# A change to a kernel

A Trainium2 kernel in raw Bass. Each change is traced through the code before it is run; then its result is given, and at the end why.

## The inputs

From the reference program:

~~~python
kernel_name = 'mk_gps_d2_gnn_r16_c71a63'
~~~

The reference program's inputs, by name, type and shape:

~~~text
x: float32 [625, 512]
src: int32 [20000]
dst: int32 [20000]
edge_weight: float32 [20000]
L0_gnn_weight: float32 [512, 512]
L0_mix_Wq: float32 [512, 512]
L0_mix_bq: float32 [512]
L0_mix_Wk: float32 [512, 512]
L0_mix_bk: float32 [512]
L0_mix_Wv: float32 [512, 512]
L0_mix_bv: float32 [512]
L0_mix_Wp: float32 [512, 512]
L0_mix_bp: float32 [512]
L0_ffn_ln1_g: float32 [512]
L0_ffn_ln1_b: float32 [512]
L0_ffn_Wq: float32 [512, 512]
L0_ffn_bq: float32 [512]
L0_ffn_Wk: float32 [512, 512]
L0_ffn_bk: float32 [512]
L0_ffn_Wv: float32 [512, 512]
L0_ffn_bv: float32 [512]
L0_ffn_Wo: float32 [512, 512]
L0_ffn_bo: float32 [512]
L0_ffn_gate_W: float32 [512, 8]
L0_ffn_gate_b: float32 [8]
L0_ffn_W1: float32 [8, 512, 2048]
L0_ffn_b1: float32 [8, 2048]
L0_ffn_W2: float32 [8, 2048, 512]
L0_ffn_b2: float32 [8, 512]
L1_gnn_Wq: float32 [2, 512, 512]
L1_gnn_bq: float32 [2, 512]
L1_gnn_Wk: float32 [2, 512, 512]
L1_gnn_Wv: float32 [2, 512, 512]
L1_gnn_Wo: float32 [2, 512, 512]
L1_gnn_bo: float32 [2, 512]
L1_gnn_W1: float32 [2, 128, 512]
L1_gnn_b1: float32 [2, 128]
L1_gnn_W2: float32 [2, 512, 128]
L1_gnn_b2: float32 [2, 512]
L1_gnn_g1: float32 [2, 512]
L1_gnn_beta1: float32 [2, 512]
L1_gnn_g2: float32 [2, 512]
L1_gnn_beta2: float32 [2, 512]
L1_gnn_ln_g: float32 [512]
L1_gnn_ln_b: float32 [512]
L1_mix_qkv_weight: float32 [1536, 512]
L1_mix_proj_weight: float32 [512, 512]
L1_mix_proj_bias: float32 [512]
L1_ffn_Wg: float32 [512, 8]
L1_ffn_W1: float32 [8, 512, 128]
L1_ffn_b1: float32 [8, 128]
L1_ffn_W2: float32 [8, 128, 512]
L1_ffn_b2: float32 [8, 512]
~~~

## The kernel

This version passes the check below. Parts that the changes do not touch are left out, as marked.

~~~python
from contextlib import ExitStack
import concourse.bass as bass
from concourse import mybir
F32 = mybir.dt.float32
BF16 = mybir.dt.bfloat16
FP16 = mybir.dt.float16
I32 = mybir.dt.int32
U32 = mybir.dt.uint32
ALU = mybir.AluOpType
ACT = mybir.ActivationFunctionType
AX = mybir.AxisListType.X
N = 625
D = 512
P = 128
KC = D // P
NC = 5
NP = N // NC
EDGES = 20000
ET = EDGES // NP
GT = 4
EG = ET // GT
EX = 8
FF = 2048
FC = FF // P
TT = 64
MAXT = (N + EX * (TT - 1)) // TT
KT = -(-N // TT)
F1 = 128
HD = 64
PAIRS = D // (2 * HD)
ASCALE = HD ** -0.5
HALF = [(0, 313), (313, 312)]
WIDE = [(0, 512), (512, 113)]
WMIN = 64
NO_EDGE = 1.0e30
EPS = 1e-5
COLS = {}
# ... lines 38 to 44 left out
NCOL = _n
ROWS = {n: i for i, n in enumerate(
    ["mix_bk", "mix_bv", "mix_bp", "ffn_bv", "ffn_bo", "ln1_g", "ln1_b", "ln_g", "ln_b", "proj_b"])}
RING = [("gnnW", "hp"), ("mixWq", "mq"), ("mixWk", "mk"), ("mixWv", "mv"), ("mixWp", "mp"), ("ffnWo", "ao"),
        ("gnnWo0", "wo0"), ("m1k", "nk"), ("gnnWo1", "wo1"), ("m1v", "nv"), ("m1q", "nq"), ("m1p", "np")]
STAGES = [
# ... lines 51 to 60 left out
UNIT = []
FIRST = {}
COUNT = {s: k for s, k, _ in STAGES}
# ... lines 64 to 66 left out
def freed_count(engine, unit):
    return sum(e == engine for e in UNIT[:unit + 1])
def build(nc, ins, out):
    ctx = ExitStack()
    with ctx:
        def sem(name):
            return ctx.enter_context(nc.semaphore(name))
        def sb(name, shape, dt=F32):
            return ctx.enter_context(nc.sbuf_tensor(name, shape, dt))
        xres = sb("xres", [NP, NC, D])
        cnt_adj = sb("cnt_adj", [NP, NC, N])
        ident = sb("ident", [P, P])
# ... lines 79 to 81 left out
        onesf = sb("onesf", [P, P])
# ... lines 83 to 93 left out
        AR = 8192 + 30901
        arena = sb("arena", [P, AR])
        def at(off, p, *dims):
            n = 1
            for d in dims:
                n *= d
            v = arena[0:p, off:off + n]
            if len(dims) == 2:
                return v.rearrange("p (a b) -> p a b", b=dims[1])
            if len(dims) == 3:
                return v.rearrange("p (a b c) -> p a b c", b=dims[1], c=dims[2])
            return v
# ... lines 106 to 111 left out
        T1, T2, T3 = [at(o_T + i * KC * N, P, KC, N) for i in range(3)]
# ... lines 113 to 116 left out
        WT = at(o_T + KC * N, NP, NC, N)
        oa = [o_A]
        def take(p, *dims, dt=F32):
            n = 1
            for d in dims:
                n *= d
            w = n if dt in (F32, I32) else (n + 1) // 2
            v = arena[0:p, oa[0]:oa[0] + w]
            oa[0] += w
            assert oa[0] <= o_M
            if dt != F32:
                v = v.bitcast(dt)[:, 0:n]
            if len(dims) == 2:
                return v.rearrange("p (a b) -> p a b", b=dims[1])
            if len(dims) == 3:
                return v.rearrange("p (a b c) -> p a b c", b=dims[1], c=dims[2])
            return v
        srci, dsti = take(NP, ET, dt=I32), take(NP, ET, dt=I32)
        wgt = take(NP, ET)
        srcf, dstf, dstr = take(NP, ET), take(NP, ET), take(NP, NC, ET)
        wpart, wrest = take(NP, 3, ET), take(NP, 2, ET)
        wbf = take(NP, ET, dt=BF16)
        ind, ind2 = take(NP, NC, ET), take(NP, NC, ET)
        iota_src, iota_dst = take(NP, N + 1, dt=FP16), take(NP, NP + 1, dt=BF16)
        one_dst, one_src = take(NP, GT, 4, P, dt=BF16), take(NP, GT, N + 1, dt=BF16)
        zero_bf = take(NP, P, dt=BF16)
        zero_rows_sb = take(TT, D)
        iota_g = take(1, 2, EG)
        g_cnt, g_a, g_b = [take(1, NC, EG) for i in range(3)]
        g_lo, g_hi, g_n = [take(1, NC) for i in range(3)]
        oa[0] = o_A
        aw = take(P, 3, KC, P)
        qt, kt = take(P, N), take(P, N)
        vv = take(NP, NC, P)
        Pr = take(NP, 2, N)
        diag = take(NP, 2, NP)
        PT = take(NP, 2 * NC, 2 * NP)
        oa[0] = o_A
        fm = take(P, 4, D)
        bd = take(P, KC, 132)
        mz = take(NP, 2, 8)
        hid = at(o_A, P, N)
        GN = at(o_A + 3000, NP, NC, D)
        EW1 = [at(0, P, KC, FF), at(o_ring + 8192, P, KC, FF)]
        EW2 = [at(o_ring, P, FC, D), at(o_ring + 16384, P, FC, D)]
        o_E = o_ring + 3 * 8192
        xs = at(o_E, TT, D)
        xsT = at(o_E + 1024, P, KC, TT)
# ... lines 165 to 174 left out
        PB = take(P, 2, N)
        hb = take(P, 4, 320)
        h1T = at(o_T + KC * N, P, EX, N)
        psum = ctx.enter_context(nc.psum_tensor("psum", [P, 8 * 512], F32))
        def bank(b, p, w, off=0):
            return psum[0:p, 512 * b + off:512 * b + off + w]
        xs_dram = nc.dram_tensor("token_rows", [(MAXT + 2) * TT, D], F32, kind="Internal").ap()
        ys_dram = nc.dram_tensor("expert_rows", [MAXT * TT, D], F32, kind="Internal").ap()
# ... lines 183 to 191 left out
        hot_ready = [sem(f"hot_ready{c}") for c in range(NC)]
        hot_free = [sem(f"hot_free{c}") for c in range(NC)]
        hot_plain = [sem(f"hot_plain{c}") for c in range(NC)]
        hot_scaled = [sem(f"hot_scaled{c}") for c in range(NC)]
        adj_full, adj_out = sem("adj_full"), sem("adj_out")
        fm_min, fm_exp = sem("fm_min"), sem("fm_exp")
        bd_zero = sem("bd_zero")
        mask_ready, nbq_ready = sem("mask_ready"), sem("nbq_ready")
        A = []
        for a in range(3):
            A.append({n: sem(f"att{a}_{n}") for n in (
                "wqk", "wv", "q", "k", "v", "qc", "kc", "vc", "score", "max", "exp", "sum", "prob", "pT", "pTc",
                "av", "ctx")})
        gates_ready, slots_ready, scattered, zero_rows = (
            sem("gates_ready"), sem("slots_ready"), sem("scattered"), sem("zero_rows"))
        gathered = [sem(f"gathered{c}") for c in range(NC)]
        M = {n: sem(f"moe_{n}") for n in (
            "first0", "first1", "second0", "second1", "xs", "xsT", "xsTa", "h", "hs", "hT", "ha", "y", "yv",
            "st", "done")}
        p_top, pb_l = sem("p_top"), sem("pb_l")
        gl_in, gl_out = sem("gl_in"), sem("gl_out")
        h_in, h_g = sem("h_in"), sem("h_g")
        l1w, b2w = sem("l1w"), sem("b2w")
        x_done, stored = sem("x_done"), sem("stored")
        def full(eng, stage, i):
            eng.wait_ge(unit_full, FIRST[stage] + i % COUNT[stage] + 1)
        def stage_out(eng, stage, upto=None):
            last = FIRST[stage] + (COUNT[stage] if upto is None else upto) - 1
            for e, s in (("a", freed_a), ("v", freed_v)):
                if e in UNIT[FIRST[stage]:last + 1]:
                    eng.wait_ge(s, freed_count(e, last))
        def unit_bank(stage, i):
            return (FIRST[stage] + i) % 8
        def out_sem(stage, i):
            return freed_a if UNIT[FIRST[stage] + i] == "a" else freed_v
# ... lines 227 to 231 left out
        def _(sp):
            sp.dma_start(srci, ins["src"]).then_inc(ld_edges, 16)
            sp.dma_start(dsti, ins["dst"]).then_inc(ld_edges, 16)
            sp.dma_start(wgt, ins["edge_w"]).then_inc(ld_edges, 16)
            sp.dma_start(xres[:], ins["x"]).then_inc(ld_x, 16)
# ... lines 237 to 245 left out
            def ring_load(n):
                full(sp, RING[n - 2][1], -1)
                sp.dma_start(ring[n % 2], ins[RING[n][0]]).then_inc(ld_ring[n % 2], 16)
            def attention_loads(a, name, between=lambda: None):
                s = A[a]
                def load(i):
                    sp.dma_start(aw[:, 0:2], ins[name][i][:, 0:2]).then_inc(s["wqk"], 16)
                    sp.dma_start(aw[:, 2:3], ins[name][i][:, 2:3]).then_inc(s["wv"], 16)
                load(0)
                between()
                with sp.Fori(0, PAIRS - 1) as i:
                    sp.wait_ge(s["k"], i + 1)
                    sp.wait_ge(s["v"], i + 1)
                    load(i + 1)
# ... lines 260 to 265 left out
            def first_weights(buf, expert):
                sp.dma_start(EW1[buf], ins["moeW1"][expert]).then_inc(M[f"first{buf}"], 16)
            def second_weights(buf, expert):
                sp.dma_start(EW2[buf], ins["moeW2"][expert]).then_inc(M[f"second{buf}"], 16)
                for q in range(2):
                    sp.dma_start(eb2[buf][q * TT:(q + 1) * TT, :],
                                 ins["moe_b2"][expert, q * (D // 2):(q + 1) * (D // 2)].partition_broadcast(TT)
                                 ).then_inc(M[f"second{buf}"], 16)
# ... lines 274 to 289 left out
            def ff_loads(l):
                sp.dma_start(ffW1[:], ins[f"ffW1_{l}"]).then_inc(ld_ff, 16)
                sp.dma_start(ffW2[:], ins[f"ffW2_{l}"]).then_inc(ld_ff, 16)
            def later_loads():
                for n in range(6, 8):
                    ring_load(n)
                ff_loads(0)
                sp.dma_start(l1W1, ins["l1W1"]).then_inc(l1w, 16)
                sp.dma_start(l1W2, ins["l1W2"]).then_inc(l1w, 16)
# ... lines 299 to 312 left out
        def _(pool):
            pool.iota(iota_src[:, 0:N], [[1, N]], base=0, channel_multiplier=0,
                      allow_small_or_imprecise_dtypes=True).then_inc(consts, 1)
            pool.iota(iota_dst[:, 0:NP], [[1, NP]], base=0, channel_multiplier=0,
                      allow_small_or_imprecise_dtypes=True).then_inc(consts, 1)
            pool.iota(iota_g[:, 0, :], [[1, EG]], base=1, channel_multiplier=0,
                      allow_small_or_imprecise_dtypes=True).then_inc(consts, 1)
            pool.iota(iota_g[:, 1, :], [[-1, EG]], base=EG, channel_multiplier=0,
                      allow_small_or_imprecise_dtypes=True).then_inc(consts, 1)
            pool.memset(onesf[:], 1.0).then_inc(consts, 1)
            pool.memset(zero_bf, 0.0).then_inc(consts, 1)
            pool.memset(twos[:], 2.0).then_inc(consts, 1)
            pool.memset(ident[:], 0.0).then_inc(consts, 1)
            pool.memset(zero_rows_sb, 0.0).then_inc(consts, 1)
            pool.memset(gateW[:, KC * EX:], 0.0).then_inc(consts, 1)
# ... lines 328 to 343 left out
            for c in range(NC):
                pool.indirect_dma_start(
                    out=xs_dram, out_offset=bass.IndirectOffsetOnAxis(ap=idx[:, c:c + 1], axis=0),
                    in_=N3[:, c, :], in_offset=None).then_inc(scattered, 16)
            pool.wait_ge(scattered, 16 * NC)
            pool.dma_start(xs, xs_dram[0:TT, :]).then_inc(M["xs"], 16)
# ... lines 350 to 352 left out
            with pool.Fori(0, total_tiles) as g:
                pool.wait_ge(M["xsT"], g + 2)
                pool.dma_start(xs, xs_dram[bass.ds((g + 2) * TT, TT), :]).then_inc(M["xs"], 16)
                pool.wait_ge(M["yv"], g + 2)
                for q in range(2):
# ... lines 358 to 361 left out
            pool.wait_ge(M["yv"], total_tiles + 1)
            pool.nop().then_inc(M["done"], 1)
            for c in range(NC):
                pool.indirect_dma_start(
                    out=yg[:, c, :], out_offset=None, in_=ys_dram,
                    in_offset=bass.IndirectOffsetOnAxis(ap=idx[:, c:c + 1], axis=0)).then_inc(gathered[c], 16)
            stage_out(pool, "ffb1")
            pool.memset(bd[:, :, :], 0.0).then_inc(bd_zero, 1)
        @block.tensor
        def _(pe):
            def take_bank(stage, i):
                n = FIRST[stage] + i
                if n >= 8:
                    e = UNIT[n - 8]
                    pe.wait_ge(freed_a if e == "a" else freed_v, freed_count(e, n - 8))
                return n % 8
            def rows_to_cols(stage, src, ready):
                for c in range(NC):
                    ready(c)
                    b = take_bank(stage, c)
                    for k in range(KC):
                        mm = pe.transpose(bank(b, P, NP, NP * k), src[:, c, k * P:(k + 1) * P], ident[0:NP, 0:NP])
                    mm.then_inc(unit_full, 1)
            def ring_ready(n):
                pe.wait_ge(ld_ring[n % 2], 16 * (n // 2 + 1))
            def product_rows(stage, srcT, n):
                ring_ready(n)
                for c in range(NC):
                    b = take_bank(stage, c)
                    for k in range(KC):
                        mm = pe.matmul(bank(b, NP, D), srcT[:, k, c * NP:(c + 1) * NP], ring[n % 2][:, k, :],
                                       start=(k == 0), stop=(k == KC - 1))
                    mm.then_inc(unit_full, 1)
            def product_cols(stage, srcT, n):
                ring_ready(n)
                for m in range(KC):
                    for h, (o, w) in enumerate(HALF):
                        b = take_bank(stage, 2 * m + h)
                        for k in range(KC):
                            mm = pe.matmul(bank(b, P, w), ring[n % 2][:, k, m * P:(m + 1) * P],
                                           srcT[:, k, o:o + w], start=(k == 0), stop=(k == KC - 1))
                        mm.then_inc(unit_full, 1)
            pe.wait_ge(consts, 13)
            pe.wait_ge(chunk_ind, 1)
            for h in range(2):
                pe.matmul(bank(h, 1, 400), onesf[0:NP, 0:1],
                          ind2.rearrange("p c t -> p (c t)")[:, 400 * h:400 * h + 400],
                          start=True, stop=True).then_inc(range_full, 1)
            pe.wait_ge(range_ready, 1)
            for c in range(NC):
# ... lines 412 to 456 left out
            def key_values(stage, kr, vr):
                for m in range(KC):
                    b = take_bank(stage, m)
                    for c in range(NC):
                        pe.matmul(bank(b, P, P), kr[:, c, m * P:(m + 1) * P], vr[:, c, m * P:(m + 1) * P],
                                  start=(c == 0), stop=(c == NC - 1))
                    for c in range(NC):
                        mm = pe.matmul(bank(b, P, WMIN, P), kr[:, c, m * P:(m + 1) * P], onesf[0:NP, 0:WMIN],
                                       start=(c == 0), stop=(c == NC - 1))
                    mm.then_inc(unit_full, 1)
            def query_products(stage, qT, w):
                for c in range(NC):
                    for h in range(2):
                        b = take_bank(stage, 2 * c + h)
                        for m in (2 * h, 2 * h + 1):
                            mm = pe.matmul(bank(b, NP, w, w * (m % 2)), qT[:, m, c * NP:(c + 1) * NP],
                                           bd[:, m, 0:w], start=True, stop=True)
                        mm.then_inc(unit_full, 1)
# ... lines 475 to 485 left out
            def attention(a, srcT):
                s = A[a]
                pe.nop().then_inc(s["ctx"], 1)
                def projection(w, i):
                    for h, (o, n) in enumerate(WIDE):
                        for k in range(KC):
                            mm = pe.matmul(bank(2 * w + h, P, n), aw[:, w, k, :], srcT[:, k, o:o + n],
                                           start=(k == 0), stop=(k == KC - 1))
                    mm.then_inc(s["qk"[w]], 1)
                def scores(i, t):
                    c, hh = divmod(t, 2)
                    if t < 2:
                        pe.wait_ge(s["qc"], i + 1)
                        pe.wait_ge(s["kc"], i + 1)
                    else:
                        pe.wait_ge(s["exp"], i * 10 + t - 1)
                    for h, (o, n) in enumerate(WIDE):
                        mm = pe.matmul(bank(2 * (t % 2) + h, NP, n), qt[hh * HD:(hh + 1) * HD, c * NP:(c + 1) * NP],
                                       kt[hh * HD:(hh + 1) * HD, o:o + n], start=True, stop=True)
                    mm.then_inc(s["score"], 1)
                def values(i):
                    pe.wait_ge(s["wv"], i * 16 + 16)
                    for c in range(NC):
                        for k in range(KC):
                            mm = pe.matmul(bank(4, NP, P, P * c), srcT[:, k, c * NP:(c + 1) * NP], aw[:, 2, k, :],
                                           start=(k == 0), stop=(k == KC - 1))
                    mm.then_inc(s["v"], 1)
                def turned(i, t):
                    c, hh = divmod(t, 2)
                    pe.wait_ge(s["prob"], i * 10 + t + 1)
                    if t == 0:
                        pe.wait_ge(s["vc"], i + 1)
                    for j in range(NC):
                        b, o = (4 + hh, NP * j) if j < 4 else (6, NP * hh)
                        mm = pe.matmul(bank(b, NP, NP, o), Pr[:, t % 2, j * NP:(j + 1) * NP], diag[:, t % 2, :],
                                       start=True, stop=True)
                    mm.then_inc(s["pT"], 1)
                def context(i, c):
                    pe.wait_ge(s["pTc"], i * 15 + 3 * c + 3)
                    pe.wait_ge(s["ctx"], i * 5 + c + 1)
                    for j in range(NC):
                        for hh in range(2):
                            mm = pe.matmul(psum[hh * HD:(hh + 1) * HD, 7 * 512:7 * 512 + NP],
                                           vv[:, j, hh * HD:(hh + 1) * HD],
                                           PT[:, c % 2 * NC + j, hh * NP:(hh + 1) * NP],
                                           start=(j == 0), stop=(j == NC - 1))
                    mm.then_inc(s["av"], 1)
                def pair(i, last):
                    for t in range(10):
                        scores(i, t)
                        if t == 1:
                            values(i)
                        if t >= 4 and t % 2 == 0:
                            context(i, t // 2 - 2)
                        if t >= 2:
                            turned(i, t - 2)
                    if not last:
                        pe.wait_ge(s["wqk"], i * 16 + 32)
                        pe.wait_ge(s["exp"], i * 10 + 9)
                        projection(0, i + 1)
                    context(i, 3)
                    turned(i, 8)
                    turned(i, 9)
                    if not last:
                        pe.wait_ge(s["exp"], i * 10 + 10)
                        projection(1, i + 1)
                    context(i, 4)
                pe.wait_ge(s["wqk"], 16)
                projection(0, 0)
                projection(1, 0)
                with pe.Fori(0, PAIRS - 1) as i:
                    pair(i, False)
                pair(PAIRS - 1, True)
                pe.wait_ge(s["ctx"], 5 * PAIRS + 1)
            attention(0, T1)
            product_rows("ao", T2, 5)
            rows_to_cols("tT", N3, lambda c: pe.wait_ge(ln_out, 2 * NC + c + 1))
            stage_out(pe, "tT")
            def gates(stage, srcT, W):
                b = take_bank(stage, 0)
                for c in range(NC):
                    for k in range(KC):
                        mm = pe.matmul(bank(b, NP, WMIN, WMIN * c), srcT[:, k, c * NP:(c + 1) * NP],
                                       W[:, k * EX:k * EX + WMIN], start=(k == 0), stop=(k == KC - 1))
                mm.then_inc(unit_full, 1)
# ... lines 571 to 580 left out
            pe.wait_ge(slots_ready, 1)
            pe.nop().then_inc(M["y"], 1)
            def tile_columns(n):
                pe.wait_ge(M["xs"], n * 16 + 16)
                pe.matmul(bank(5, P, TT), xs[:, 0:P], ident[0:TT, 0:TT], start=True, stop=True)
                for k4 in range(1, KC):
                    mm = pe.transpose(bank(5, P, TT, TT * k4), xs[:, k4 * P:(k4 + 1) * P], ident[0:TT, 0:TT])
                mm.then_inc(M["xsT"], 1)
# ... lines 589 to 664 left out
            def hidden(stage, first):
                for n in range(COUNT[stage]):
                    f, h = divmod(first + n, 2)
                    o, w = HALF[h]
                    b = take_bank(stage, n)
                    for k in range(KC):
                        mm = pe.matmul(bank(b, P, w), l1W1[:, k, f * P:(f + 1) * P], T1[:, k, o:o + w],
                                       start=(k == 0), stop=(k == KC - 1))
                    mm.then_inc(unit_full, 1)
# ... lines 674 to 684 left out
            for c in range(NC):
                b = take_bank("o1", c)
                for f in range(EX):
                    pe.matmul(bank(b, NP, D), h1T[:, f, c * NP:(c + 1) * NP], l1W2[:, f, :], start=(f == 0), stop=False)
                pe.matmul(bank(b, NP, D), twos[:], b2rows[:], start=False, stop=True).then_inc(unit_full, 1)
        @block.scalar
        def _(act):
            def chunk_view(b):
                return bank(b, P, KC * NP).rearrange("p (k n) -> p k n", k=KC)
            def cols_out(stage, dst):
                for c in range(NC):
                    full(act, stage, c)
                    act.activation(dst[:, :, c * NP:(c + 1) * NP], chunk_view(unit_bank(stage, c)),
                                   ACT.Copy).then_inc(freed_a, 1)
            def rows_out(stage, dst, func=ACT.Copy):
                for c in range(NC):
                    full(act, stage, c)
                    act.activation(dst[:, c, :], bank(unit_bank(stage, c), NP, D), func).then_inc(freed_a, 1)
            def deviation(n):
                act.wait_ge(ln_var, n + 1)
                act.activation(small[0:NP, 40:45], small[0:NP, 30:35], ACT.Sqrt).then_inc(ln_sd, 1)
            deviation(0)
            act.wait_ge(range_ready, 1)
            for c in range(NC):
                first = act.value_load(bounds[0:1, 0, c:c + 1], min_val=0, max_val=EG - 1)
                k = act.value_load(bounds[0:1, 1, c:c + 1], min_val=1, max_val=EG)
                with act.Fori(0, k) as j:
                    g = nc.s_assert_within(first + j, 0, EG - 1,
                                           skip_runtime_bounds_check_because="a chunk's groups end below EG")
                    for s in range(GT):
                        act.wait_ge(hot_plain[c], j * GT + s + 1)
                        e = bass.ds(g * GT + s, 1)
                        for v in (1, 2):
                            done = act.activation(one_dst[:, s, v, 0:NP], one_dst[:, s, 3, 0:NP], ACT.Copy,
                                                  scale=wpart[:, v, e])
                        done.then_inc(hot_scaled[c], 1)
                act.wait_ge(adj_full, c + 1)
                b0 = 4 * (c % 2)
                for q in range(4):
                    o, w = WIDE[q % 2]
                    dst = (Wrows if q < 2 else cnt_adj)[:, c, o:o + w]
                    act.activation(dst, bank(b0 + q, NP, w), ACT.Copy).then_inc(adj_out, 1)
            cols_out("xnT0", T1)
            rows_out("hp", N2)
            for s in range(NC):
                full(act, "WT", 2 * s)
                act.activation(WT[:, s, 0:4 * NP], bank(unit_bank("WT", 2 * s), NP, 4 * NP), ACT.Copy).then_inc(freed_a, 1)
            for n in range(8 + NC):
                act.wait_ge(fm_min, n + 1)
                p, w = (P, HALF[n % 2][1]) if n < 8 else (NP, D)
                act.activation(fm[0:p, 1, 0:w], fm[0:p, 0, 0:w], ACT.Exp).then_inc(fm_exp, 1)
            cols_out("moT", T3)
            deviation(1)
            cols_out("yT", T1)
            def attention(a, bk, dst):
                s = A[a]
                def queries(i):
                    act.wait_ge(s["q"], i + 1)
                    act.activation(qt, psum[:, 0:N], ACT.Identity, bias=nbq[:, bass.ds(i + a * KC, 1)],
                                   scale=-ASCALE).then_inc(s["qc"], 1)
                def keys(i):
                    act.wait_ge(s["k"], i + 1)
                    if bk:
                        act.activation(kt, psum[:, 1024:1024 + N], ACT.Identity,
                                       bias=cols[:, bass.ds(i + COLS[bk][0], 1)]).then_inc(s["kc"], 1)
                    else:
                        act.activation(kt, psum[:, 1024:1024 + N], ACT.Copy).then_inc(s["kc"], 1)
                def exponentials(i, t):
                    act.wait_ge(s["max"], i * 10 + t + 1)
                    if t >= 2:
                        act.wait_ge(s["pT"], i * 10 + t - 1)
                    sc = psum[0:NP, 1024 * (t % 2):1024 * (t % 2) + N]
                    nmax = small[0:NP, 80 + t:81 + t]
                    act.activation(Pr[:, t % 2, :], sc, ACT.Exp, bias=nmax, scale=-1.0,
                                   accum_out=None if a else small[0:NP, 120 + t:121 + t]).then_inc(s["exp"], 1)
                def turned_out(i, t):
                    c, hh = divmod(t, 2)
                    act.wait_ge(s["pT"], i * 10 + t + 1)
                    act.activation(PT[:, c % 2 * NC:c % 2 * NC + 4, hh * NP:(hh + 1) * NP],
                                   bank(4 + hh, NP, 4 * NP).rearrange("p (j n) -> p j n", j=4),
                                   ACT.Copy).then_inc(s["pTc"], 1)
                    if hh:
                        act.activation(PT[:, c % 2 * NC + 4, :], bank(6, NP, 2 * NP), ACT.Copy).then_inc(s["pTc"], 1)
                def context_out(i, c):
                    act.wait_ge(s["av"], i * 5 + c + 1)
                    act.activation(dst[:, bass.ds(i, 1), c * NP:(c + 1) * NP], bank(7, P, NP).unsqueeze(1),
                                   ACT.Copy).then_inc(s["ctx"], 1)
                def pair(i, last):
                    for t in range(10):
                        exponentials(i, t)
                        if t >= 4 and t % 2 == 0:
                            context_out(i, t // 2 - 2)
                        if t >= 2:
                            turned_out(i, t - 2)
                    if not last:
                        queries(i + 1)
                    context_out(i, 3)
                    turned_out(i, 8)
                    turned_out(i, 9)
                    if not last:
                        keys(i + 1)
                    context_out(i, 4)
                queries(0)
                keys(0)
                with act.Fori(0, PAIRS - 1) as i:
                    pair(i, False)
                pair(PAIRS - 1, True)
            act.wait_ge(ld_const, 16 * 6)
            act.wait_ge(nbq_ready, 3)
            attention(0, "ffn_bk", T2)
            deviation(2)
            cols_out("tT", T3)
            act.wait_ge(gl_in, 1)
            act.activation(small[0:NP, 240:280], small[0:NP, 160:200], ACT.Exp).then_inc(gl_out, 1)
            act.wait_ge(slots_ready, 1)
            def tile_columns(n):
                act.wait_ge(M["xsT"], n + 1)
                act.activation(xsT.rearrange("p a b -> p (a b)"), bank(5, P, KC * TT), ACT.Copy).then_inc(M["xsTa"], 1)
            tile_columns(0)
            with act.Fori(0, EX) as e:
                k = act.value_load(tiles[0:1, 0, bass.ds(e, 1)], min_val=1, max_val=KT)
                b0 = act.value_load(tiles[0:1, 1, bass.ds(e, 1)], min_val=0, max_val=MAXT - 1)
                with act.Fori(0, k) as j:
                    g = b0 + j
                    act.wait_ge(M["y"], g + 1)
                    for b in range(2):
                        act.wait_ge(M["hT"], g * 2 + b + 1)
                        for j4 in range(4):
                            for q in range(2):
                                f = q * (FC // 2) + b * 4 + j4
                                done = act.activation(hT[:, f, :], bank(2 + b, P, TT, P * j4 + TT * q),
                                                      ACT.Gelu_apprx_tanh,
                                                      bias=cols[:, bass.ds(e * FC + (COLS["moe_b1"][0] + f), 1)])
                            done.then_inc(M["ha"], 1)
                    tile_columns(g + 1)
            deviation(3)
            cols_out("xnT1", T1)
            def batch_deviation(n):
                act.wait_ge(bn_var, n + 1)
                act.activation(small[:, 40:44], small[:, 30:34], ACT.Sqrt).then_inc(bn_sd, 1)
            for l in range(2):
                attention(1 + l, None, T3)
                batch_deviation(2 * l)
                if l == 0:
                    rows_out("nk", N1, ACT.Relu)
                else:
                    rows_out("nv", N3)
                for h, (o, w) in enumerate(HALF):
                    full(act, f"ffa{l}", h)
                    act.activation(hid[:, o:o + w], bank(unit_bank(f"ffa{l}", h), P, w), ACT.Relu,
                                   bias=col(f"b1{l}")).then_inc(freed_a, 1)
                batch_deviation(2 * l + 1)
            for m in range(KC):
                for h, (o, w) in enumerate(HALF):
                    full(act, "nq", 2 * m + h)
                    act.activation(T3[:, m, o:o + w], bank(unit_bank("nq", 2 * m + h), P, w), ACT.Relu).then_inc(freed_a, 1)
            rows_out("gN", GN)
            cols_out("noT", T2)
            deviation(4)
            deviation(5)
# ... lines 845 to 847 left out
            for w in range(2):
                for h, (o, n) in enumerate([(0, 4 * NP), (4 * NP, NP)]):
                    full(act, "pb", 2 * w + h)
                    act.activation(PB[:, w, o:o + n], bank(unit_bank("pb", 2 * w + h), P, n), ACT.Copy).then_inc(freed_a, 1)
            for n in range(16):
                f, h = divmod(n, 2)
# ... lines 854 to 858 left out
        def _(ve):
            done = [0]
            def link(ins_):
                done[0] += 1
                ins_.then_inc(dve, 1)
                ve.wait_ge(dve, done[0])
            def layer_norm(n, src, dst, gamma=None, beta=None):
                for c in range(NC):
                    ve.bn_stats(small[0:NP, 6 * c:6 * c + 6], src[:, c, :]) if c < NC - 1 else link(
                        ve.bn_stats(small[0:NP, 6 * c:6 * c + 6], src[:, c, :]))
                for c in range(NC):
                    i_ = ve.bn_aggr(small[0:NP, 50 + 2 * c:52 + 2 * c], small[0:NP, 6 * c:6 * c + 6])
                link(i_)
                mv = small[0:NP, 50:60].rearrange("p (c t) -> p c t", t=2)
                ve.tensor_scalar(small[0:NP, 30:35], mv[:, :, 1], EPS, None, ALU.add).then_inc(ln_var, 1)
                ve.wait_ge(ln_sd, n + 1)
                link(ve.reciprocal(small[0:NP, 60:65], small[0:NP, 40:45]))
                for c in range(NC):
                    i_ = ve.tensor_scalar(dst[:, c, :], src[:, c, :], mv[:, c, 0:1], small[0:NP, 60 + c:61 + c],
                                          ALU.subtract, ALU.mult)
                    if gamma is None:
                        i_.then_inc(ln_out, 1)
                    else:
                        link(i_)
                        link(ve.tensor_tensor(dst[:, c, :], dst[:, c, :], row(gamma), ALU.mult))
                        ve.tensor_tensor(dst[:, c, :], dst[:, c, :], row(beta), ALU.add).then_inc(ln_out, 1)
            ve.wait_ge(ld_edges, 48)
            link(ve.tensor_copy(srcf, srci))
# ... lines 887 to 889 left out
            link(ve.tensor_scalar(ind, dstr, 0.0, None, ALU.is_ge))
            ve.scalar_tensor_tensor(ind2, dstr, float(NP), ind, ALU.is_lt, ALU.mult).then_inc(chunk_ind, 1)
            link(ve.tensor_copy(wbf, wgt))
            link(ve.tensor_copy(wpart[:, 0], wbf))
# ... lines 894 to 953 left out
            for c in range(NC):
                full(ve, "mk", c)
                link(ve.tensor_tensor(fm[0:NP, 2, :], bank(unit_bank("mk", c), NP, D), row("mix_bk"), ALU.add))
                ve.tensor_scalar(fm[0:NP, 0, :], fm[0:NP, 2, :], 0.0, None, ALU.min).then_inc(fm_min, 1)
                ve.wait_ge(fm_exp, 8 + c + 1)
                ve.scalar_tensor_tensor(N1[:, c, :], fm[0:NP, 2, :], 1.0, fm[0:NP, 1, :], ALU.add,
# ... lines 960 to 964 left out
            def diagonal_blocks(stage, hd, turn):
                ve.wait_ge(bd_zero, turn)
                for m in range(KC):
                    full(ve, stage, m)
                    b = unit_bank(stage, m)
                    for h in range(P // hd):
                        r = slice(h * hd, (h + 1) * hd)
                        ve.tensor_copy(bd[r, m, r], psum[r, 512 * b + h * hd:512 * b + (h + 1) * hd])
                        i_ = ve.tensor_copy(bd[r, m, P + h:P + h + 1], psum[r, 512 * b + P:512 * b + P + 1])
                    i_.then_inc(freed_v, 1)
            def divided(stage, hd, dst, eps=None):
                nh = P // hd
                for c in range(NC):
                    for h in range(2):
# ... lines 979 to 986 left out
                        for m in range(2):
                            o = (2 * h + m) * P
                            i_ = ve.tensor_tensor(
                                dst[:, c, o:o + P].rearrange("p (h d) -> p h d", d=hd),
                                v[:, m, 0:P].rearrange("p (h d) -> p h d", d=hd),
                                z[:, m, :].unsqueeze(2).to_broadcast([NP, nh, hd]), ALU.mult)
                            if m == 0:
                                link(i_)
                        i_.then_inc(freed_v, 1)
                        ve.wait_ge(freed_v, freed_count("v", FIRST[stage] + 2 * c + h))
            def add_rows(stage, base, dst, bias):
                for c in range(NC):
                    full(ve, stage, c)
                    link(ve.tensor_tensor(dst[:, c, :], bank(unit_bank(stage, c), NP, D), base[:, c, :], ALU.add))
                    ve.tensor_tensor(dst[:, c, :], dst[:, c, :], row(bias), ALU.add).then_inc(freed_v, 1)
                ve.wait_ge(freed_v, freed_count("v", FIRST[stage] + NC - 1))
            diagonal_blocks("mkv", 64, 1)
            divided("mo", 64, N2)
            add_rows("mp", xres, xres, "mix_bp")
            layer_norm(1, xres, N1)
            for a, name in enumerate(["ffn_bq", "bq0", "bq1"]):
                ve.tensor_scalar(nbq[:, a * KC:(a + 1) * KC], cols[:, COLS[name][0]:COLS[name][0] + KC], -ASCALE,
                                 None, ALU.mult).then_inc(nbq_ready, 1)
            def attention(a, bv):
                s = A[a]
                def values(i):
                    ve.wait_ge(s["v"], i + 1)
                    for c, w in ((0, 4), (4, 1)):
                        src_ = bank(4 + c // 4, NP, P * w).rearrange("p (c d) -> p c d", d=P)
                        if bv:
                            b_ = rows[:, ROWS[bv], bass.ds(i * P, P)].unsqueeze(1).to_broadcast([NP, w, P])
                            i_ = ve.tensor_tensor(vv[:, c:c + w, :], src_, b_, ALU.add)
                        else:
                            i_ = ve.tensor_copy(vv[:, c:c + w, :], src_)
                    i_.then_inc(s["vc"], 1)
                def largest(i, t):
                    ve.wait_ge(s["score"], i * 10 + t + 1)
                    sc = psum[0:NP, 1024 * (t % 2):1024 * (t % 2) + N]
                    if a:
                        ve.memset(small[0:1, 90 + t:91 + t], 0.0)
                        ve.tensor_tensor_reduce(sc, sc, maskb[:, t // 2, :], 1.0, 3.0e38, ALU.add, ALU.min,
                                                small[0:NP, 80 + t:81 + t]).then_inc(s["max"], 1)
                    else:
                        ve.tensor_reduce(small[0:NP, 80 + t:81 + t], sc, AX, ALU.min).then_inc(s["max"], 1)
                def sums(i, t):
                    total = small[0:NP, 120 + t:121 + t]
                    inv = small[0:NP, 140 + t:141 + t]
                    n = 2 if a else 1
                    ve.wait_ge(s["exp"], i * 10 + t + 1)
                    if a:
                        ve.tensor_tensor_reduce(Pr[:, t % 2, :], Pr[:, t % 2, :], cnt_adj[:, t // 2, :], 1.0, 1e-16,
                                                ALU.mult, ALU.add, total).then_inc(s["sum"], 1)
                        ve.wait_ge(s["sum"], i * 20 + 2 * t + 1)
                    ve.reciprocal(inv, total).then_inc(s["sum"], 1)
                    ve.wait_ge(s["sum"], i * (10 * n) + n * (t + 1))
                    if t >= 2:
                        ve.wait_ge(s["pT"], i * 10 + t - 1)
                    ve.tensor_scalar(diag[:, t % 2, :], ident[0:NP, 0:NP], inv, None,
                                     ALU.mult).then_inc(s["prob"], 1)
                with ve.Fori(0, PAIRS) as i:
                    for t in range(11):
                        if t < 10:
                            largest(i, t)
                        if t >= 1:
                            sums(i, t - 1)
                        if t == 1:
                            values(i)
            attention(0, "ffn_bv")
            add_rows("ao", N1, N2, "ffn_bo")
            layer_norm(2, N2, N3, "ln1_g", "ln1_b")
            lg = small[0:NP, 160:200].rearrange("p (c e) -> p c e", e=EX)
            ex = small[0:NP, 240:280].rearrange("p (c e) -> p c e", e=EX)
            one = small[0:NP, 640:680].rearrange("p (c e) -> p c e", e=EX)
            tmp = small[0:NP, 280:320].rearrange("p (c e) -> p c e", e=EX)
            mx = small[0:NP, 320:325]
            sm = small[0:NP, 325:330]
            gw = small[0:NP, 330:335]
            v5 = small[0:NP, 335:340]
            bc = lambda x: x.unsqueeze(2).to_broadcast([NP, NC, EX])
            def exp_gates(stage, n, bias):
                full(ve, stage, 0)
                v = bank(unit_bank(stage, 0), NP, NC * WMIN).rearrange("p (c e) -> p c e", e=WMIN)[:, :, 0:EX]
                if bias:
                    i_ = ve.tensor_tensor(lg, v, gate_b[:].unsqueeze(1).to_broadcast([NP, NC, EX]), ALU.add)
                else:
                    i_ = ve.tensor_copy(lg, v)
                i_.then_inc(freed_v, 1)
                ve.wait_ge(freed_v, freed_count("v", FIRST[stage]))
                link(ve.tensor_reduce(mx, lg, AX, ALU.max))
                ve.tensor_tensor(lg, lg, bc(mx), ALU.subtract).then_inc(gl_in, 1)
                ve.wait_ge(gl_out, n)
                link(ve.tensor_reduce(sm, ex, AX, ALU.add))
# ... lines 1079 to 1088 left out
            link(ve.tensor_reduce(v5, tmp, AX, ALU.max))
            ve.tensor_tensor(one, e8.unsqueeze(1).to_broadcast([NP, NC, EX]), bc(v5), ALU.is_equal).then_inc(gates_ready, 1)
            steps = small[0:NP, 500:500 + KT]
            over = small[0:NP, 512:512 + EX * KT].rearrange("p (e k) -> p e k", k=KT)
# ... lines 1093 to 1112 left out
            ve.tensor_tensor(tmp, bank(b, NP, NC * EX).rearrange("p (c e) -> p c e", e=EX),
                             big.unsqueeze(1).to_broadcast([NP, NC, EX]), ALU.add).then_inc(freed_v, 1)
            ve.wait_ge(freed_v, freed_count("v", FIRST["rank"]))
            link(ve.tensor_tensor(tmp, tmp, one, ALU.mult))
# ... lines 1117 to 1122 left out
            ve.wait_ge(slots_ready, 1)
            ve.nop().then_inc(M["yv"], 1)
            with ve.Fori(0, EX // 2) as i:
                for par in range(2):
# ... lines 1127 to 1141 left out
            layer_norm(3, xres, N2)
            ve.tensor_scalar(maskb, cnt_adj[:], 0.5, NO_EDGE, ALU.is_lt, ALU.mult).then_inc(mask_ready, 1)
            ve.wait_ge(mask_ready, 1)
            def batch_norm(n, g, beta):
                for m in range(KC):
                    for h, (o, w) in enumerate(HALF):
                        i_ = ve.bn_stats(small[:, 400 + 12 * m + 6 * h:406 + 12 * m + 6 * h], T2[:, m, o:o + w])
                link(i_)
                for m in range(KC):
                    i_ = ve.bn_aggr(small[:, 460 + 2 * m:462 + 2 * m], small[:, 400 + 12 * m:412 + 12 * m])
                link(i_)
                mv = small[:, 460:468].rearrange("p (m t) -> p m t", t=2)
                ve.tensor_scalar(small[:, 30:34], mv[:, :, 1], EPS, None, ALU.add).then_inc(bn_var, 1)
                ve.wait_ge(bn_sd, n + 1)
                link(ve.reciprocal(small[:, 470:474], small[:, 40:44]))
                link(ve.tensor_tensor(small[:, 474:478], small[:, 470:474], cols[:, COLS[g][0]:COLS[g][0] + 4], ALU.mult))
                link(ve.tensor_tensor(small[:, 478:482], small[:, 474:478], mv[:, :, 0], ALU.mult))
                link(ve.tensor_tensor(small[:, 482:486], cols[:, COLS[beta][0]:COLS[beta][0] + 4], small[:, 478:482],
                                      ALU.subtract))
                for m in range(KC):
                    i_ = ve.tensor_scalar(T2[:, m, :], T2[:, m, :], small[:, 474 + m:475 + m], small[:, 482 + m:483 + m],
                                          ALU.mult, ALU.add)
                    i_.then_inc(bn_out, 1)
                ve.wait_ge(bn_out, 4 * (n + 1))
            def add_cols(stage, base, bias):
                for n in range(8):
                    m, h = divmod(n, 2)
                    o, w = HALF[h]
                    full(ve, stage, n)
                    ve.scalar_tensor_tensor(T2[:, m, o:o + w], bank(unit_bank(stage, n), P, w), col(bias, m),
                                            base[:, m, o:o + w], ALU.add, ALU.add).then_inc(freed_v, 1)
                ve.wait_ge(freed_v, freed_count("v", FIRST[stage] + 7))
            for l in range(2):
                attention(1 + l, None)
                add_cols(f"wo{l}", T1 if l == 0 else T2, f"bo{l}")
                batch_norm(2 * l, f"g1{l}", f"beta1{l}")
                add_cols(f"ffb{l}", T2, f"b2{l}")
                batch_norm(2 * l + 1, f"g2{l}", f"beta2{l}")
            diagonal_blocks("nkv", 32, 2)
            divided("no", 32, N2, 1e-15)
            stage_out(ve, "gN")
            layer_norm(4, GN, GN, "ln_g", "ln_b")
            ve.wait_ge(ln_out, 5 * NC)
            for c in range(NC):
                i_ = ve.tensor_tensor(xres[:, c, :], xres[:, c, :], GN[:, c, :], ALU.add)
            link(i_)
# ... lines 1188 to 1200 left out
            for w in range(2):
                ve.tensor_copy(pbl[:, w, :, :], pr[:, :, w].unsqueeze(2).to_broadcast([NP, NC, P])).then_inc(pb_l, 1)
            stage_out(ve, "pb")
            for n in range(16):
# ... lines 1205 to 1209 left out
                for q in range(2):
                    ve.tensor_tensor(hb[:, q, 0:w], bank(b, P, w), PB[:, q, o:o + w], ALU.mult).then_inc(h_in, 1)
                ve.wait_ge(h_g, 2 * n + 2)
                ve.tensor_tensor(h1T[:, f, o:o + w], hb[:, 2, 0:w], hb[:, 3, 0:w], ALU.add).then_inc(freed_v, 1)
# ... lines 1214 to 1217 left out
def kernel(**inputs):
# ... lines 1219 to 1222 left out
    def as_rows(x):
        return x.reshape(NC, NP, D).transpose(1, 0, 2)
    def edges(x):
        return x.reshape(ET, NP).T
    def weight(w):
        return w.reshape(w.shape[0] // P, P, w.shape[1]).transpose(1, 0, 2)
    def pair_weights(q, k, v):
        w = np.stack([q, k, v]).reshape(3, KC, P, PAIRS, P)
        return w.transpose(3, 2, 0, 1, 4)
# ... lines 1232 to 1262 left out
    ins = {k[3:]: nc.dram_tensor(k, v.shape, mybir.dt.from_np(v.dtype), kind="ExternalInput").ap()
           for k, v in arrays.items()}
    out = nc.dram_tensor("out_rows", [NP, NC, D], F32, kind="ExternalOutput").ap()
# ... lines 1266 to 1269 left out
~~~

## The check

Each version is built for the chip and then run in the instruction-level simulator with its race detector on. The run must end, and the outputs must be finite and agree with the reference within bounds. A version can fail by a data race, a semaphore race, a deadlock, NaN or inf, wrong values, a read of memory that it has not written, or a refusal by the build. The simulator fills memory that was never written with NaN and refuses most reads of bytes that still belong to an earlier tile.

## Change 1, to the kernel above

~~~diff
--- before.py
+++ after.py
@@ -149,7 +149,8 @@
         qt, kt = take(P, N), take(P, N)
         vv = take(NP, NC, P)
         Pr = take(NP, 2, N)
-        diag = take(NP, 2, NP)
+        diag = take(NP, 4, NP)
+        inv_rows = take(P, NP)
         PT = take(NP, 2 * NC, 2 * NP)
         oa[0] = o_A
         fm = take(P, 4, D)
@@ -201,7 +202,7 @@
         for a in range(3):
             A.append({n: sem(f"att{a}_{n}") for n in (
                 "wqk", "wv", "q", "k", "v", "qc", "kc", "vc", "score", "max", "exp", "sum", "prob", "pT", "pTc",
-                "av", "ctx")})
+                "bc", "bcc", "av", "ctx")})
         gates_ready, slots_ready, scattered, zero_rows = (
             sem("gates_ready"), sem("slots_ready"), sem("scattered"), sem("zero_rows"))
         gathered = [sem(f"gathered{c}") for c in range(NC)]
@@ -512,16 +513,25 @@
                     mm.then_inc(s["v"], 1)
                 def turned(i, t):
                     c, hh = divmod(t, 2)
-                    pe.wait_ge(s["prob"], i * 10 + t + 1)
+                    if a:
+                        pe.wait_ge(s["sum"], i * 20 + 2 * t + 1)
+                    else:
+                        pe.wait_ge(s["exp"], i * 10 + t + 1)
                     if t == 0:
                         pe.wait_ge(s["vc"], i + 1)
+                    if hh == 0:
+                        pe.wait_ge(s["bcc"], i * 5 + c + 1)
                     for j in range(NC):
                         b, o = (4 + hh, NP * j) if j < 4 else (6, NP * hh)
-                        mm = pe.matmul(bank(b, NP, NP, o), Pr[:, t % 2, j * NP:(j + 1) * NP], diag[:, t % 2, :],
-                                       start=True, stop=True)
+                        mm = pe.transpose(bank(b, NP, NP, o), Pr[:, t % 2, j * NP:(j + 1) * NP], ident[0:NP, 0:NP])
                     mm.then_inc(s["pT"], 1)
                 def context(i, c):
                     pe.wait_ge(s["pTc"], i * 15 + 3 * c + 3)
+                    pe.wait_ge(s["prob"], i * 10 + 2 * c + 2)
+                    for hh in range(2):
+                        mm = pe.matmul(psum[hh * HD:(hh + 1) * HD, 6 * 512 + 256:6 * 512 + 256 + NP],
+                                       onesf[0:NP, 0:HD], diag[:, (2 * c + hh) % 4, :], start=True, stop=True)
+                    mm.then_inc(s["bc"], 1)
                     pe.wait_ge(s["ctx"], i * 5 + c + 1)
                     for j in range(NC):
                         for hh in range(2):
@@ -736,7 +746,7 @@
             cols_out("moT", T3)
             deviation(1)
             cols_out("yT", T1)
-            def attention(a, bk, dst):
+            def attention(a, bk):
                 s = A[a]
                 def queries(i):
                     act.wait_ge(s["q"], i + 1)
@@ -760,30 +770,36 @@
                 def turned_out(i, t):
                     c, hh = divmod(t, 2)
                     act.wait_ge(s["pT"], i * 10 + t + 1)
+                    if hh == 0:
+                        if c >= 2:
+                            act.wait_ge(s["av"], i * 5 + c - 1)
+                        else:
+                            act.wait_ge(s["ctx"], i * 5 + 1)
                     act.activation(PT[:, c % 2 * NC:c % 2 * NC + 4, hh * NP:(hh + 1) * NP],
                                    bank(4 + hh, NP, 4 * NP).rearrange("p (j n) -> p j n", j=4),
                                    ACT.Copy).then_inc(s["pTc"], 1)
                     if hh:
                         act.activation(PT[:, c % 2 * NC + 4, :], bank(6, NP, 2 * NP), ACT.Copy).then_inc(s["pTc"], 1)
-                def context_out(i, c):
-                    act.wait_ge(s["av"], i * 5 + c + 1)
-                    act.activation(dst[:, bass.ds(i, 1), c * NP:(c + 1) * NP], bank(7, P, NP).unsqueeze(1),
-                                   ACT.Copy).then_inc(s["ctx"], 1)
+                def inverses_out(i, c):
+                    act.wait_ge(s["bc"], i * 5 + c + 1)
+                    act.wait_ge(s["ctx"], i * 5 + c + 1)
+                    act.activation(inv_rows, bank(6, P, NP, 256), ACT.Copy).then_inc(s["bcc"], 1)
                 def pair(i, last):
                     for t in range(10):
                         exponentials(i, t)
                         if t >= 4 and t % 2 == 0:
-                            context_out(i, t // 2 - 2)
+                            inverses_out(i, t // 2 - 2)
                         if t >= 2:
                             turned_out(i, t - 2)
                     if not last:
                         queries(i + 1)
-                    context_out(i, 3)
+                    inverses_out(i, 3)
                     turned_out(i, 8)
                     turned_out(i, 9)
                     if not last:
                         keys(i + 1)
-                    context_out(i, 4)
+                    inverses_out(i, 4)
+                act.nop().then_inc(s["bcc"], 1)
                 queries(0)
                 keys(0)
                 with act.Fori(0, PAIRS - 1) as i:
@@ -791,7 +807,7 @@
                 pair(PAIRS - 1, True)
             act.wait_ge(ld_const, 16 * 6)
             act.wait_ge(nbq_ready, 3)
-            attention(0, "ffn_bk", T2)
+            attention(0, "ffn_bk")
             deviation(2)
             cols_out("tT", T3)
             act.wait_ge(gl_in, 1)
@@ -823,7 +839,7 @@
                 act.wait_ge(bn_var, n + 1)
                 act.activation(small[:, 40:44], small[:, 30:34], ACT.Sqrt).then_inc(bn_sd, 1)
             for l in range(2):
-                attention(1 + l, None, T3)
+                attention(1 + l, None)
                 batch_deviation(2 * l)
                 if l == 0:
                     rows_out("nk", N1, ACT.Relu)
@@ -1007,7 +1023,7 @@
             for a, name in enumerate(["ffn_bq", "bq0", "bq1"]):
                 ve.tensor_scalar(nbq[:, a * KC:(a + 1) * KC], cols[:, COLS[name][0]:COLS[name][0] + KC], -ASCALE,
                                  None, ALU.mult).then_inc(nbq_ready, 1)
-            def attention(a, bv):
+            def attention(a, bv, dst):
                 s = A[a]
                 def values(i):
                     ve.wait_ge(s["v"], i + 1)
@@ -1039,10 +1055,15 @@
                         ve.wait_ge(s["sum"], i * 20 + 2 * t + 1)
                     ve.reciprocal(inv, total).then_inc(s["sum"], 1)
                     ve.wait_ge(s["sum"], i * (10 * n) + n * (t + 1))
-                    if t >= 2:
-                        ve.wait_ge(s["pT"], i * 10 + t - 1)
-                    ve.tensor_scalar(diag[:, t % 2, :], ident[0:NP, 0:NP], inv, None,
+                    if t >= 4:
+                        ve.wait_ge(s["av"], i * 5 + t // 2 - 1)
+                    ve.tensor_scalar(diag[:, t % 4, :], ident[0:NP, 0:NP], inv, None,
                                      ALU.mult).then_inc(s["prob"], 1)
+                def context_out(i, c):
+                    ve.wait_ge(s["av"], i * 5 + c + 1)
+                    ve.wait_ge(s["bcc"], i * 5 + c + 2)
+                    ve.tensor_tensor(dst[:, bass.ds(i, 1), c * NP:(c + 1) * NP], bank(7, P, NP).unsqueeze(1),
+                                     inv_rows.unsqueeze(1), ALU.mult).then_inc(s["ctx"], 1)
                 with ve.Fori(0, PAIRS) as i:
                     for t in range(11):
                         if t < 10:
@@ -1051,7 +1072,11 @@
                             sums(i, t - 1)
                         if t == 1:
                             values(i)
-            attention(0, "ffn_bv")
+                        if t >= 5 and t % 2:
+                            context_out(i, t // 2 - 2)
+                    context_out(i, 3)
+                    context_out(i, 4)
+            attention(0, "ffn_bv", T2)
             add_rows("ao", N1, N2, "ffn_bo")
             layer_norm(2, N2, N3, "ln1_g", "ln1_b")
             lg = small[0:NP, 160:200].rearrange("p (c e) -> p c e", e=EX)
@@ -1172,7 +1197,7 @@
                                             base[:, m, o:o + w], ALU.add, ALU.add).then_inc(freed_v, 1)
                 ve.wait_ge(freed_v, freed_count("v", FIRST[stage] + 7))
             for l in range(2):
-                attention(1 + l, None)
+                attention(1 + l, None, T3)
                 add_cols(f"wo{l}", T1 if l == 0 else T2, f"bo{l}")
                 batch_norm(2 * l, f"g1{l}", f"beta1{l}")
                 add_cols(f"ffb{l}", T2, f"b2{l}")
~~~

### Trace

1. The diff, hunk by hunk.
 - Arena: `diag` grows from 2 to 4 slots of 125 columns, and `inv_rows` [128, 125] is new, 375 words more per partition.
 - Semaphores: `bc` and `bcc` are added to each of three attentions, six in all.
 - PE `turned`: the wait on `prob` becomes one on `exp` (a = 0) or `sum` (a > 0). For even t there is a new wait on `bcc`. Matmul by `diag` becomes a transpose by `ident`, into banks 4, 5, 6.
 - PE `context`: a wait on `prob`, then two matmuls of `onesf` by `diag` into bank 6 columns 256..380, then `bc` +1.
 - ACT `turned_out`: new waits on `av` or `ctx` for even t.
 - ACT: `context_out` becomes `inverses_out`, which waits `bc` and `ctx`, copies bank 6 to `inv_rows` and increments `bcc`. A nop increments `bcc` once at the start.
 - DVE `sums`: the wait on `pT` becomes one on `av` for t >= 4; `diag` is indexed by t % 4.
 - DVE `context_out` is new: it reads bank 7 and `inv_rows`, writes `dst`, increments `ctx`. `dst` arguments move from ACT to DVE.

2. Space. 375 words is 1500 bytes per partition in the region after `o_A`. The offset `o_M` and the ring layout are in omitted lines, so the total against `assert oa[0] <= o_M` cannot be formed. Growth is small, and nothing printed shows it failing. The semaphore total cannot be fully formed either, since lines 183 to 191 are missing.

3. Operand legality of the new instructions. `pe.transpose(bank(b, NP, NP, o), Pr[...], ident[0:NP, 0:NP])` is fp32 from SBUF to PSUM with an identity of the input's partition count, the form already used by `rows_to_cols`. The `onesf` products contract over 125 partitions and write 64 partitions from 0 and from 64, 125 columns, ending at column 381 of a 512-column bank. The DVE product has one PSUM input (bank 7) and one SBUF input (`inv_rows`), within the one-PSUM-tensor rule the Trainium skill's PSUM page gives. All are legal.

4. First trip, a = 0, i = 0, PE order from `pair`: scores 0; scores 1, values; scores 2, turned 0; scores 3, turned 1; scores 4, context 0, turned 2; scores 5, turned 3; and so on. ACT order: exp 0; exp 1; exp 2, turned_out 0; exp 3, turned_out 1; exp 4, `inverses_out(0, 0)`, turned_out 2.

5. Trips t = 0 to 3. The ACT nop sets `bcc` to 1 and the PE nop sets `ctx` to 1. `turned(0, 0)` waits `exp` >= 1, `vc` >= 1 and `bcc` >= 0*5+0+1 = 1: met. It makes `pT` = 1. `exponentials(0, 2)` waits `pT` >= 1: met. `turned(0, 1)` has hh = 1, no `bcc` wait, and makes `pT` = 2. `exponentials(0, 3)` waits `pT` >= 2: met. `turned_out(0, 0)` waits `ctx` >= 1: met. `turned_out(0, 1)` brings `pTc` to 3.

6. Does DVE reach what `context(0, 0)` needs? `sums(0)` to `sums(3)` have no `av` wait, since t < 4, so `prob` reaches 4. PE scores 4 waits `exp` >= 3, which is met, and `largest(4)` raises `max` to 5. `context(0, 0)` waits `pTc` >= 3, `prob` >= 2, then `bc` becomes 1, then `ctx` >= 1 is met, and `av` becomes 1. This part runs through.

7. Bank 6 at that point: the `onesf` products are issued after `pTc` >= 3, whose third increment is the ACT copy out of bank 6. No reader is in the bank then. The start flag clears written bits of bank 6, but transposes only overwrite, so nothing accumulated is lost.

8. Next on PE is `turned(0, 2)`: c = 1, hh = 0. It runs `pe.wait_ge(s["bcc"], i * 5 + c + 1)`, which is `bcc` >= 2. Who gives the second increment? The only incrementers are the one nop and `inverses_out`. So `inverses_out(0, 0)` must run first.

9. Can ACT reach `inverses_out(0, 0)`? In `pair` it stands after `exponentials(i, t)` for t = 4. That call runs `if t >= 2: act.wait_ge(s["pT"], i * 10 + t - 1)`, which is `pT` >= 3. The third `pT` increment is the last transpose of `turned(0, 2)`. ACT therefore stops before its `inverses_out(0, 0)` with `pT` at 2.

10. The cycle: PE holds `turned(0, 2)` for `bcc` = 2; ACT holds `exponentials(0, 4)` for `pT` = 3; each increment lies behind the other engine's wait in its own queue. Could an earlier attention leave a surplus? Each `a` has its own dictionary, and a = 0 is the first use, so `bcc` is 1. Could ACT pull the copy ahead? ACT is strict FIFO, and the wait is in its stream.

11. Did the old code have this cycle? Its `turned(0, 2)` waited only `prob` >= 3, from DVE, and the PE wait on ACT's copy came in `context` through `ctx`, after `pT` had advanced. The new `bcc` wait is what closes the loop.

12. DVE stops too: after `sums(3)` it is at `largest(0, 5)`, which needs `score` >= 6, and PE scores 5 follows `turned(0, 2)`. No engine is left to break it.

13. Remaining places, briefly. `context_out` at t = 5 waits `av` >= 1 and `bcc` >= 2, consistent in count. `inverses_out(0, 1)` waits `ctx` >= 2, so `inv_rows` is not overwritten before DVE reads it. `diag` slot 0 is rewritten by t = 4 only after `av` >= 1. These orders are sound but lie past the stop. Before the stop, `Pr` slot 0 is rewritten only after `pT` >= 1, and `PT` slots are first writes, so no earlier race appears.

14. Ranking: the PE and ACT wait cycle in the first pair of the first attention is certain on every schedule, and nothing printed fails ahead of it. The forecast is a deadlock with PE at `turned(0, 2)` and ACT at `exponentials(0, 4)`.

Verdict before the run: it deadlocks (chance of passing: 2 in 100).

### Result

The version deadlocked.

~~~text
DeadlockException: Deadlock detected!
simulate(): machine quiescent with 19 timeline(s) still parked — deadlock:
  Core 0: PE waits for ACT, ACT waits for PE.
  The program has branches, so an instruction said to be still to come may never run.
  Core 0: PE is stuck at I-1292 (Matmult, kernel.py:526): att0_bcc (Sem164) is 1 and must be >= 2. ACT I-4363 (Activation,
~~~

## Trying a fix

Step 10 found this cycle: PE's Matmult, line 526, needs `att0_bcc` 2 and finds 1. The message is cut at ACT's entry. ACT's copy must precede `exponentials(i, 4)`; dropping PE's wait instead would expose bank 6 to transposes during the read.

~~~diff
--- before.py
+++ after.py
@@ -787,7 +787,7 @@
                 def pair(i, last):
                     for t in range(10):
-                        exponentials(i, t)
                         if t >= 4 and t % 2 == 0:
                             inverses_out(i, t // 2 - 2)
+                        exponentials(i, t)
                         if t >= 2:
                             turned_out(i, t - 2)
~~~

At t = 4, `inverses_out(i, 0)` needs only `bc` and `ctx`, both reachable before `pT` 3, so `bcc` 2 releases `turned(i, 2)`. At t = 6 and 8 DVE's `context_out` for the previous chunk needs only exponentials already issued. The tail counts close at `ctx` and `bcc` 5(i + 1) + 1. The remaining risk is a race over reused arena words in left-out lines, or a hidden fault past the old stop. Chance of passing: 85 in 100.

The patched version passed the check.

The pass confirms the new ACT order for this check; the patched version was not run on a chip. It cures the cycle and keeps the waits that guard bank 6. It gives up a freedom: `exponentials` 4, 6 and 8 now queue behind waits on `bc` and `ctx`. "needs only exponentials" is false: `context_out` also waits on `av` and `bcc`.

## Why change 1 failed

The rule that decides the case is in the code: each engine runs its stream in order, so an increment placed behind a wait cannot serve the instruction that the wait depends on. Before the change, `turned` waited only on DVE's `prob` and, at t = 0, on `vc`, and ACT owed it nothing directly. A chip would hang too (not run): the Trainium skill's page on hangs lists unsatisfiable semaphore waits as a cause.

The trace in hindsight. The trace's forecast was right, and steps 8 to 10 decided it. One slip, step 3: "ending at column 381"; 125 columns from 256 end at 380, as step 1 itself has it. Nothing hangs on it. Step 2 left the space total and semaphore count open because of left-out lines; the version was built and simulated, so the build accepted both. Step 13's later orders lie past the stop and were not reached in the failing run; the patched version ran through them and no second fault showed.

To carry over. When a change adds a cross-engine wait, find the instruction that gives the needed increment and check that no wait ahead of it on its own engine needs, directly or through another engine, something that the newly waiting instruction or one behind it in its stream still has to produce.
